# A change to a kernel

A Trainium2 kernel in Tile for eight cores. Each change is traced through the code before it is run; then its result is given, and at the end why.

## The kernel

This version passes the check below.

~~~python
import math
import ml_dtypes
import numpy as np
import concourse.bass as bass
import concourse.tile as tile
from concourse import mybir
_N_CORES = 8
BF = mybir.dt.bfloat16
F32 = mybir.dt.float32
U32 = mybir.dt.uint32
ACT = mybir.ActivationFunctionType
ALU = mybir.AluOpType
E = 16
def input_shard_spec():
    ax = ("core_a", "core_b", "hbm")
    return {"x": (ax, None, None), "ctx_2048": (ax, None, None)}
def _consts():
    bf = ml_dtypes.bfloat16
    cb = np.zeros((128, 384), np.float32)
    for h in range(8):
        g, j = h // 4, h % 4
        for ch in range(8):
            col = g * 32 + ch * 4 + j
            for d in (0, 64):
                cb[h * 8 + ch, col + d] = 1.0
                if ch < 4:
                    cb[h * 8 + ch + 4, 128 + col + d] = -1.0
                else:
                    cb[h * 8 + ch - 4, 128 + col + d] = 1.0
    cb[:, 256:384] = np.eye(128)
    inv = (1.0 / 10000.0 ** (np.arange(0, 8, 2, dtype=np.float32) / 8)).astype(np.float32)
    t = np.arange(256, dtype=np.float32)
    ct = np.zeros((128, 512 + 20), np.float32)
    for p in range(128):
        f = (t * inv[((p % 32) // 4) % 4]).astype(np.float32)
        ct[p, 0:256] = np.cos(f)
        ct[p, 256:512] = np.sin(f)
    ct[:, 512:528] = np.arange(16)
    for j in range(4):
        ct[j::4, 528 + j] = 1.0
    return cb.astype(bf), ct
def kernel(tc: tile.TileContext, ins: dict, outs: list) -> None:
    nc = tc.nc
    out = outs[0]
    x, ctx = ins["x"], ins["ctx_2048"]
    g_ = lambda n: ins["L0_ffn_" + n]
    a_ = lambda n: ins["L0_xattn_" + n]
    cb_np, ct_np = _consts()
    cb_d = nc.inline_tensor(cb_np, name="k_cb")
    ct_d = nc.inline_tensor(ct_np, name="k_ct")
    PS = bass.MemoryType.PSUM
    def wtile():
        return psC.tile([128, 512], F32, name="cps", tag="c")
    def wtileb():
        return psC.tile([128, 1024], BF, name="cpsb", tag="c")
    with (
        tc.tile_pool(name="cst", bufs=1) as cst,
        tc.tile_pool(name="wk", bufs=2) as wk,
        tc.tile_pool(name="psC", bufs=1, space=PS) as psC,
        tc.tile_pool(name="psG", bufs=1, space=PS) as psG,
        tc.tile_pool(name="psV", bufs=1, space=PS) as psV,
        tc.tile_pool(name="psY", bufs=1, space=PS) as psY,
    ):
        xv = x.rearrange("(q two) c t -> (two c) q t", two=2)
        cv_ = ctx.rearrange("(q two) c t -> (two c) q t", two=2)
        xs = cst.tile([128, 4, 256], BF, name="xs")
        cs = cst.tile([128, 4, 256], BF, name="cs")
        cb = cst.tile([128, 384], BF, name="cb")
        ct = cst.tile([128, 532], F32, name="ct")
        w4 = cst.tile([64, 4, 2, 64], BF, name="w4")
        bqk = cst.tile([64, 2], BF, name="bqk")
        bvo = cst.tile([128, 2], BF, name="bvo")
        dmy = cst.tile([128, 2], F32, name="dmy")
        wbd = cst.tile([128, 2, 2, 128], BF, name="wbd")
        nc.vector.memset(wbd[:], 0.0)
        def wld(eng, i, n):
            eng.dma_start(out=w4[:, i], in_=a_(n)[:, :].unsqueeze(1).to_broadcast((64, 2, 64)))
        wld(nc.sync, 1, "Wk")
        nc.scalar.dma_start(out=cb[:], in_=cb_d[:, :])
        nc.sync.dma_start(out=xs[:, 0, :], in_=xv[:, 0])
        nc.scalar.dma_start(out=ct[:], in_=ct_d[:, :])
        wld(nc.gpsimd, 0, "Wq")
        nc.sync.dma_start(out=cs[:, 0, :], in_=cv_[:, 0])
        with nc.allow_non_contiguous_dma(reason="small bias columns"):
            nc.sync.dma_start(out=bqk[:, 1:2], in_=a_("bk")[:].unsqueeze(1))
            nc.gpsimd.dma_start(out=bqk[:, 0:1], in_=a_("bq")[:].unsqueeze(1))
            nc.sync.dma_start(out=cs[:, 1:4, :], in_=cv_[:, 1:4])
            wld(nc.sync, 2, "Wv")
            nc.sync.dma_start(out=xs[:, 1:4, :], in_=xv[:, 1:4])
            wld(nc.gpsimd, 3, "Wo")
            for hf in range(2):
                nc.gpsimd.dma_start(out=bvo[64 * hf : 64 * hf + 64, 0:1], in_=a_("bv")[:].unsqueeze(1))
                nc.gpsimd.dma_start(out=bvo[64 * hf : 64 * hf + 64, 1:2], in_=a_("bo")[:].unsqueeze(1))
        nc.vector.memset(dmy[:], 0.0)
        nc.scalar.activation(dmy[:, 0:1], dmy[:, 1:2], ACT.Exp)
        wr = cst.tile([16, 256], BF, name="wr")
        rb = cst.tile([128, 16], BF, name="rb")
        wg = cst.tile([128, 17, 2, 128], BF, name="wg")
        wu = cst.tile([128, 17, 2, 128], BF, name="wu")
        wd = cst.tile([128, 17, 256], BF, name="wd")
        def late_loads():
            nc.sync.dma_start(out=wr[:], in_=g_("Wr")[:, :])
            nc.sync.dma_start(out=rb[:], in_=g_("bias")[:].unsqueeze(0).to_broadcast((128, 16)))
            for t_, n in ((wg, "Wg"), (wu, "Wu")):
                nc.sync.dma_start(out=t_[:, 16, :, :], in_=g_("s" + n).rearrange("(k p) i -> p k i", p=128))
            nc.sync.dma_start(out=wd[:, 16, :], in_=g_("sWd")[:, :])
            for e0 in (0, 4, 8, 12):
                for t_, n in ((wg, "Wg"), (wu, "Wu")):
                    nc.sync.dma_start(
                        out=t_[:, e0 : e0 + 4, :, :],
                        in_=g_(n)[e0 : e0 + 4].rearrange("e (k p) i -> p e k i", p=128),
                    )
                nc.sync.dma_start(out=wd[:, e0 : e0 + 4, :], in_=g_("Wd")[e0 : e0 + 4].rearrange("e i h -> i e h"))
        ident = cb[:, 256:384]
        km = [cst.tile([128, 4, 256], BF, name=f"km{q}") for q in range(4)]
        powc = cst.tile([128, 4], F32, name="powc")
        nc.gpsimd.memset(powc[:], -0.5)
        wvo = cst.tile([128, 2, 128], BF, name="wvo")
        nc.vector.memset(wvo[:], 0.0)
        bexp = cst.tile([128, 4], F32, name="bexp")
        va = cst.tile([128, 8, 2, 8, 9], BF, name="va")
        def dup(i):
            return w4[:, i].rearrange("p a b -> p (a b)")
        def prep_qk(i):
            ps = wtile()
            nc.tensor.matmul(
                ps[:, :128],
                dup(i),
                cb[:64, 0:256].rearrange("p (r d o) -> p r d o", r=2, d=2)[:, :, 0, :],
                start=True,
                stop=True,
            )
            for hf in range(2):
                sl = slice(64 * hf, 64 * hf + 64)
                nc.vector.tensor_copy(wbd[sl, i, :, sl], ps[sl, 0:128].rearrange("p (r o) -> p r o", r=2))
        def prep_bias():
            ps = wtile()
            for i in range(2):
                for r in range(2):
                    c0 = i * 2 + r
                    nc.tensor.matmul(
                        ps[:, c0 : c0 + 1], cb[:64, r * 128 : r * 128 + 128], bqk[:, i : i + 1], start=True, stop=True
                    )
            nc.vector.tensor_copy(bexp[:], ps[:, 0:4])
        def prep_vo(i):
            ps = wtile()
            nc.tensor.matmul(ps[:, 0:64], dup(2 + i), ident[:64, :64], start=True, stop=True)
            for hf in range(2):
                sl = slice(64 * hf, 64 * hf + 64)
                nc.vector.tensor_copy(wvo[sl, i, sl], ps[sl, 0:64])
        boe = cst.tile([128, 1], F32, name="boe")
        wrT = cst.tile([128, 2, 16], BF, name="wrT")
        def prep_late():
            prep_vo(1)
            ps = wtile()
            nc.tensor.matmul(ps[:, 0:1], wvo[:, 1, :], bvo[:, 0:1], start=True, stop=True)
            nc.vector.tensor_tensor(boe[:], ps[:, 0:1], bvo[:, 1:2], ALU.add)
            psb = wtileb()
            for k in range(2):
                nc.tensor.transpose(psb[:, k * 16 : k * 16 + 16], wr[:, k * 128 : k * 128 + 128], ident[:16, :16])
            nc.vector.tensor_copy(wrT[:], psb[:, 0:32].rearrange("p (k e) -> p k e", k=2))
        xn = cst.tile([128, 4, 256], BF, name="xn")
        mv1 = cst.tile([128, 4, 2], F32, name="mv1")
        rs1 = cst.tile([128, 2, 4], F32, name="rs1")
        def ln1(qs):
            q0, n = qs[0], len(qs)
            for q in qs:
                st = wk.tile([128, 6], F32, name="st1", bufs=4)
                nc.vector.bn_stats(st[:], xs[:, q, :])
                nc.vector.bn_aggr(mv1[:, q, :], st[:])
            nc.vector.tensor_scalar(rs1[:, 0, q0 : q0 + n], mv1[:, q0 : q0 + n, 1], 1e-5, None, ALU.add)
            nc.gpsimd.tensor_tensor(rs1[:, 1, q0 : q0 + n], rs1[:, 0, q0 : q0 + n], powc[:, 0:n], ALU.pow)
            for q in qs:
                nc.vector.tensor_scalar(
                    xn[:, q, :], xs[:, q, :], mv1[:, q, 0:1], rs1[:, 1, q : q + 1], ALU.subtract, ALU.mult
                )
        def v_proj(q):
            ps = wtile()
            for sh in range(2):
                nc.tensor.matmul(
                    ps[:, sh * 128 : sh * 128 + 128], cs[:, q, sh * 128 : sh * 128 + 128], wvo[:, 0, :], start=True, stop=True
                )
            for b in range(2):
                nc.vector.tensor_copy(
                    va[:, 2 * q + b, :, :, 0:8],
                    ps[:, 0:256].rearrange("p (sh b h c) -> p sh b h c", sh=2, b=2, h=8)[:, :, b],
                )
        qd = [cst.tile([128, 256], BF, name=f"qd{q}") for q in range(4)]
        def qk_proj(q, i):
            src = (xn, cs)[i]
            ps = wtile()
            for r in range(2):
                nc.tensor.matmul(
                    ps[:, r * 256 : r * 256 + 256], wbd[:, i, r, :], src[:, q, :], start=True, stop=True
                )
            tmp = wk.tile([128, 2, 256], F32, name="rot", bufs=3)
            for r in range(2):
                nc.vector.scalar_tensor_tensor(
                    tmp[:, r, :],
                    ps[:, r * 256 : r * 256 + 256],
                    bexp[:, 2 * i + r : 2 * i + r + 1],
                    ct[:, r * 256 : r * 256 + 256],
                    ALU.add,
                    ALU.mult,
                )
            eng = nc.vector if q == 0 and i == 0 else nc.gpsimd
            if i == 0:
                eng.tensor_tensor(qd[q][:], tmp[:, 0, :], tmp[:, 1, :], ALU.add)
            else:
                kd = wk.tile([128, 256], BF, name="kd", bufs=2)
                eng.tensor_tensor(kd[:], tmp[:, 0, :], tmp[:, 1, :], ALU.add)
                for j in range(4):
                    if q == 0:
                        nc.scalar.activation(km[q][:, j, :], kd[:], ACT.Copy, scale=ct[:, 528 + j : 529 + j])
                    else:
                        nc.sync.dma_start(out=km[q][j::4, j, :], in_=kd[j::4, :])
        pvs = {}
        def scores(u, psS):
            q, j, b = u // 8, (u // 2) % 4, u % 2
            s = psS.tile([128, 2, 2, 256], F32, name="s", tag="s")
            for sh in range(2):
                for g in range(2):
                    r = slice(64 * b + 32 * g, 64 * b + 32 * g + 32)
                    nc.tensor.matmul(
                        s[:, g, sh, :], km[q][r, j, sh * 128 : sh * 128 + 128], qd[q][r, :], start=True, stop=True
                    )
            p = wk.tile([128, 2, 2, 256], BF, name="p", bufs=4)
            nc.scalar.activation(p[:], s[:], ACT.Exp, scale=1.0 / math.sqrt(8.0))
            return p
        def pvmm(u, p):
            q, j, b = u // 8, (u // 2) % 4, u % 2
            if u % 8 == 0:
                pvs[q] = psV.tile([128, 2, 2, 8, 9], F32, name="pv")
            pv = pvs[q]
            for g in range(2):
                h = 4 * g + j
                for th in range(2):
                    for sh in range(2):
                        nc.tensor.matmul(
                            pv[:, b, th, h, :],
                            p[:, g, sh, th * 128 : th * 128 + 128],
                            va[:, 2 * q + b, sh, h, :],
                            start=(sh == 0),
                            stop=(sh == 1),
                        )
        def norm(q, att):
            pv = pvs.pop(q)
            rec = wk.tile([128, 2, 2, 8, 1], F32, name="rec")
            nc.vector.reciprocal(rec[:], pv[:, :, :, :, 8:9])
            for b in range(2):
                nc.vector.tensor_tensor(
                    att[:, :, b, :].rearrange("p th (h c) -> p th h c", h=8),
                    pv[:, b, :, :, 0:8],
                    rec[:, b].to_broadcast((128, 2, 8, 8)),
                    ALU.mult,
                )
        st_ = []
        for q in range(4):
            st_.append(
                dict(
                    x1=cst.tile([128, 256], F32, name=f"x1_{q}"),
                    hT=cst.tile([128, 2, 128], BF, name=f"hT_{q}"),
                    wb=cst.tile([128, 16, 128], BF, name=f"wb_{q}"),
                    ev=cst.tile([128, 8, 256], BF, name=f"ev_{q}"),
                )
            )
        def post(q, att):
            d = st_[q]
            x1, hT = d["x1"], d["hT"]
            psb = wtileb()
            for th in range(2):
                nc.tensor.transpose(
                    psb[:, th * 128 : th * 128 + 128], att[:, th, :, :].rearrange("p b o -> p (b o)"), ident
                )
            yield
            attT = wk.tile([128, 256], BF, name="attT")
            nc.vector.tensor_copy(attT[:], psb[:, 0:256])
            ps = wtile()
            nc.tensor.matmul(ps[:, 0:256], wvo[:, 1, :], attT[:], start=True, stop=True)
            yield
            nc.vector.scalar_tensor_tensor(x1[:], ps[:, 0:256], boe[:, 0:1], xs[:, q, :], ALU.add, ALU.add)
            st = wk.tile([128, 6], F32, name="st2")
            mv = wk.tile([128, 2], F32, name="mv2")
            rs = wk.tile([128, 2], F32, name="rs2")
            nc.vector.bn_stats(st[:], x1[:])
            nc.vector.bn_aggr(mv[:], st[:])
            nc.vector.tensor_scalar(rs[:, 1:2], mv[:, 1:2], 1e-5, None, ALU.add)
            nc.gpsimd.tensor_tensor(rs[:, 0:1], rs[:, 1:2], powc[:, 0:1], ALU.pow)
            yield
            hn = wk.tile([128, 256], F32, name="hn")
            hl = wk.tile([128, 2, 256], BF, name="hl")
            nc.vector.tensor_scalar(hl[:, 0, :], x1[:], mv[:, 0:1], rs[:, 0:1], ALU.subtract, ALU.mult)
            nc.gpsimd.tensor_scalar(hn[:], x1[:], mv[:, 0:1], rs[:, 0:1], ALU.subtract, ALU.mult)
            nc.gpsimd.tensor_tensor(hl[:, 1, :], hn[:], hl[:, 0, :], ALU.subtract)
            yield
            psb = wtileb()
            for l in range(2):
                for k in range(2):
                    nc.tensor.transpose(
                        psb[:, (2 * l + k) * 128 : (2 * l + k) * 128 + 128], hl[:, l, k * 128 : k * 128 + 128], ident
                    )
            yield
            hlo = wk.tile([128, 2, 128], BF, name="hlo")
            nc.vector.tensor_copy(hT[:], psb[:, 0:256].rearrange("p (k t) -> p k t", k=2))
            nc.vector.tensor_copy(hlo[:], psb[:, 256:512].rearrange("p (k t) -> p k t", k=2))
            ps = wtile()
            for k in range(2):
                nc.tensor.matmul(ps[:, 0:16], hT[:, k, :], wrT[:, k, :], start=(k == 0), stop=False)
            for k in range(2):
                nc.tensor.matmul(ps[:, 0:16], hlo[:, k, :], wrT[:, k, :], start=False, stop=(k == 1))
            yield
            lg = wk.tile([128, 16], F32, name="lg")
            nc.vector.tensor_tensor(lg[:], ps[:, 0:16], rb[:], ALU.add)
            m8 = wk.tile([128, 8], F32, name="m8")
            i8 = wk.tile([128, 8], U32, name="i8")
            i8f = wk.tile([128, 2], F32, name="i8f")
            sm = wk.tile([128, 8], F32, name="sm")
            ex = wk.tile([128, 16], F32, name="ex")
            mk = wk.tile([128, 2, 16], F32, name="mk")
            wt = wk.tile([128, 16], BF, name="wt")
            nc.vector.max(m8[:], lg[:])
            nc.vector.tensor_scalar(sm[:, 0:1], m8[:, 0:1], -1.0, None, ALU.mult)
            nc.scalar.activation(ex[:], lg[:], ACT.Exp, bias=sm[:, 0:1], accum_out=sm[:, 1:2])
            nc.scalar.activation(sm[:, 2:3], m8[:, 1:2], ACT.Exp, bias=sm[:, 0:1])
            nc.vector.max_index(i8[:], m8[:], lg[:])
            nc.vector.tensor_copy(i8f[:], i8[:, 0:2])
            nc.vector.tensor_scalar(mk[:, 0, :], ct[:, 512:528], i8f[:, 0:1], None, ALU.is_equal)
            nc.vector.scalar_tensor_tensor(mk[:, 1, :], ct[:, 512:528], i8f[:, 1:2], mk[:, 0, :], ALU.is_equal, ALU.add)
            yield
            nc.vector.scalar_tensor_tensor(sm[:, 3:4], sm[:, 1:2], 1e-9, sm[:, 2:3], ALU.mult, ALU.add)
            nc.vector.tensor_scalar(sm[:, 4:5], sm[:, 3:4], 1.0, None, ALU.add)
            nc.vector.reciprocal(sm[:, 5:6], sm[:, 4:5])
            nc.vector.scalar_tensor_tensor(wt[:], ex[:], sm[:, 5:6], mk[:, 1, :], ALU.mult, ALU.mult)
            psb = wtileb()
            nc.tensor.transpose(psb[:16, 0:128], wt[:], ident)
            yield
            wts = wk.tile([16, 128], BF, name="wts")
            nc.vector.tensor_copy(wts[:], psb[:16, 0:128])
            scr = nc.dram_tensor(f"k_scr{q}", [16, 128], BF)
            nc.sync.dma_start(out=scr[:, :], in_=wts[:])
            nc.sync.dma_start(out=d["wb"][:], in_=scr[:, :].unsqueeze(0).to_broadcast((128, 16, 128)))
        def ffn(q, psF, silu):
            d = st_[q]
            x1, hT, wb = d["x1"], d["hT"], d["wb"]
            y = psY.tile([128, 256], F32, name="y")
            order = [16] + list(range(16))
            groups = [order[0:1]] + [order[k : k + 2] for k in range(1, 17, 2)]
            for gi, es in enumerate(groups):
                n = len(es)
                gt = psF.tile([128, 512], F32, name="fps", tag="f")
                gu = gt[:].rearrange("p (a w t) -> p a w t", a=2, w=2)[:, 0:n]
                for a, e in enumerate(es):
                    for w, wt_ in ((0, wg), (1, wu)):
                        for k in range(2):
                            nc.tensor.matmul(gu[:, a, w, :], wt_[:, e, k, :], hT[:, k, :], start=(k == 0), stop=(k == 1))
                av = wk.tile([128, 2, 128], F32, name="av", bufs=3)
                bv_ = wk.tile([128, 2, 128], BF, name="bv", bufs=4)
                if silu:
                    nc.scalar.activation(av[:, 0:n], gu[:, :, 0, :], ACT.Silu)
                    nc.vector.tensor_tensor(bv_[:, 0:n], av[:, 0:n], gu[:, :, 1, :], ALU.mult)
                else:
                    th = wk.tile([128, 2, 128], F32, name="th", bufs=3)
                    nc.scalar.activation(th[:, 0:n], gu[:, :, 0, :], ACT.Tanh, scale=0.5)
                    nc.vector.scalar_tensor_tensor(av[:, 0:n], th[:, 0:n], 1.0, gu[:, :, 0, :], ALU.add, ALU.mult)
                    nc.vector.scalar_tensor_tensor(bv_[:, 0:n], av[:, 0:n], 0.5, gu[:, :, 1, :], ALU.mult, ALU.mult)
                cv = bv_
                if es[0] != 16:
                    cv = wk.tile([128, 2, 128], BF, name="cv", bufs=4)
                    eng = nc.vector if silu and gi % 2 else nc.gpsimd
                    eng.tensor_tensor(cv[:, 0:n], bv_[:, 0:n], wb[:, es[0] : es[0] + n, :], ALU.mult)
                for a, e in enumerate(es):
                    nc.tensor.matmul(
                        y[:],
                        cv[:, a, :],
                        wd[:, e, :],
                        start=(gi == 0 and a == 0),
                        stop=(gi == len(groups) - 1 and a == n - 1),
                    )
            mine = wk.tile([128, 256], BF, name="mine")
            nc.vector.tensor_tensor(mine[:], y[:], x1[:], ALU.add)
            ev = d["ev"]
            with tc.collective(replica_groups=[list(range(8))], shared_outs=[ev[:]], sems=1) as cc:
                (recv,) = cc.sems
                inc = cc.remote_dma_broadcast_einops(ev[:], mine[:], remote_sem=recv, repeat="R p f -> S p R f")
                cc.wait_inc(recv, inc, acquire=[ev[:]])
        ov = out.rearrange("(r s two) c t -> s (two c) r t", s=4, two=2)
        def store(q):
            nc.sync.dma_start(out=ov[q], in_=st_[q]["ev"][:])
        prep_qk(1)
        prep_bias()
        qk_proj(0, 1)
        ln1([0])
        prep_qk(0)
        qk_proj(0, 0)
        prep_vo(0)
        v_proj(0)
        nc.gpsimd.memset(va[:, :, :, :, 8:9], 1.0)
        for q in range(1, 4):
            nc.gpsimd.memset(km[q][:], 0.0)
        atts = [cst.tile([128, 2, 2, 64], BF, name=f"att{q}") for q in range(4)]
        def run(g):
            for _ in g:
                pass
        with tc.tile_pool(name="psS", bufs=2, space=PS) as psS:
            prev = None
            for u in range(33):
                p = scores(u, psS) if u < 32 else None
                if prev is not None:
                    pu, pp = prev
                    pvmm(pu, pp)
                    if pu % 8 == 7:
                        norm(pu // 8, atts[pu // 8])
                prev = (u, p)
                if u == 0:
                    qk_proj(1, 1)
                    ln1([1, 2, 3])
                    qk_proj(1, 0)
                    v_proj(1)
                    late_loads()
                    for q in range(2, 4):
                        qk_proj(q, 1)
                        qk_proj(q, 0)
                        v_proj(q)
                    prep_late()
            run(post(0, atts[0]))
            ffn(0, psG, False)
            run(post(1, atts[1]))
            run(post(2, atts[2]))
        with tc.tile_pool(name="psF", bufs=4, space=PS, reuse_waits="tile") as psF:
            run(post(3, atts[3]))
            ffn(1, psF, False)
            store(0)
            ffn(2, psF, True)
            store(1)
            ffn(3, psF, True)
            store(2)
            store(3)
~~~

## The check

Each version is built for the chip and then run in the instruction-level simulator with its race detector on. The run must end, and the outputs must be finite and agree with the reference within bounds. A version can fail by a data race, a semaphore race, a deadlock, NaN or inf, wrong values, a read of memory that it has not written, or a refusal by the build. The simulator fills memory that was never written with NaN and refuses most reads of bytes that still belong to an earlier tile. Tile gives a tile its slot at its first write; tiles of one tag take their slots in the order in which the code first writes them, while other ready work may be reordered; a deadlock over slots is found when the kernel is built.

## Change 1, to the kernel above

~~~diff
--- before.py
+++ after.py
@@ -78,19 +78,15 @@
         wld(nc.sync, 1, "Wk")
         nc.scalar.dma_start(out=cb[:], in_=cb_d[:, :])
         nc.sync.dma_start(out=xs[:, 0, :], in_=xv[:, 0])
+        wld(nc.scalar, 0, "Wq")
+        nc.sync.dma_start(out=cs[:, 0, :], in_=cv_[:, 0])
         nc.scalar.dma_start(out=ct[:], in_=ct_d[:, :])
-        wld(nc.gpsimd, 0, "Wq")
-        nc.sync.dma_start(out=cs[:, 0, :], in_=cv_[:, 0])
         with nc.allow_non_contiguous_dma(reason="small bias columns"):
             nc.sync.dma_start(out=bqk[:, 1:2], in_=a_("bk")[:].unsqueeze(1))
-            nc.gpsimd.dma_start(out=bqk[:, 0:1], in_=a_("bq")[:].unsqueeze(1))
-            nc.sync.dma_start(out=cs[:, 1:4, :], in_=cv_[:, 1:4])
-            wld(nc.sync, 2, "Wv")
-            nc.sync.dma_start(out=xs[:, 1:4, :], in_=xv[:, 1:4])
-            wld(nc.gpsimd, 3, "Wo")
-            for hf in range(2):
-                nc.gpsimd.dma_start(out=bvo[64 * hf : 64 * hf + 64, 0:1], in_=a_("bv")[:].unsqueeze(1))
-                nc.gpsimd.dma_start(out=bvo[64 * hf : 64 * hf + 64, 1:2], in_=a_("bo")[:].unsqueeze(1))
+            nc.sync.dma_start(out=bqk[:, 0:1], in_=a_("bq")[:].unsqueeze(1))
+        nc.sync.dma_start(out=cs[:, 1:4, :], in_=cv_[:, 1:4])
+        wld(nc.sync, 2, "Wv")
+        nc.sync.dma_start(out=xs[:, 1:4, :], in_=xv[:, 1:4])
         nc.vector.memset(dmy[:], 0.0)
         nc.scalar.activation(dmy[:, 0:1], dmy[:, 1:2], ACT.Exp)
         wr = cst.tile([16, 256], BF, name="wr")
@@ -99,6 +95,11 @@
         wu = cst.tile([128, 17, 2, 128], BF, name="wu")
         wd = cst.tile([128, 17, 256], BF, name="wd")
         def late_loads():
+            wld(nc.sync, 3, "Wo")
+            with nc.allow_non_contiguous_dma(reason="small bias columns"):
+                for hf in range(2):
+                    nc.sync.dma_start(out=bvo[64 * hf : 64 * hf + 64, 0:1], in_=a_("bv")[:].unsqueeze(1))
+                    nc.sync.dma_start(out=bvo[64 * hf : 64 * hf + 64, 1:2], in_=a_("bo")[:].unsqueeze(1))
             nc.sync.dma_start(out=wr[:], in_=g_("Wr")[:, :])
             nc.sync.dma_start(out=rb[:], in_=g_("bias")[:].unsqueeze(0).to_broadcast((128, 16)))
             for t_, n in ((wg, "Wg"), (wu, "Wu")):
@@ -113,8 +114,6 @@
                 nc.sync.dma_start(out=wd[:, e0 : e0 + 4, :], in_=g_("Wd")[e0 : e0 + 4].rearrange("e i h -> i e h"))
         ident = cb[:, 256:384]
         km = [cst.tile([128, 4, 256], BF, name=f"km{q}") for q in range(4)]
-        powc = cst.tile([128, 4], F32, name="powc")
-        nc.gpsimd.memset(powc[:], -0.5)
         wvo = cst.tile([128, 2, 128], BF, name="wvo")
         nc.vector.memset(wvo[:], 0.0)
         bexp = cst.tile([128, 4], F32, name="bexp")
@@ -132,16 +131,20 @@
             )
             for hf in range(2):
                 sl = slice(64 * hf, 64 * hf + 64)
-                nc.vector.tensor_copy(wbd[sl, i, :, sl], ps[sl, 0:128].rearrange("p (r o) -> p r o", r=2))
+                src_ = ps[sl, 0:128].rearrange("p (r o) -> p r o", r=2)
+                if hf:
+                    nc.scalar.copy(wbd[sl, i, :, sl], src_)
+                else:
+                    nc.vector.tensor_copy(wbd[sl, i, :, sl], src_)
         def prep_bias():
-            ps = wtile()
+            ps = psY.tile([128, 256], F32, name="bps", tag="y")
             for i in range(2):
                 for r in range(2):
                     c0 = i * 2 + r
                     nc.tensor.matmul(
                         ps[:, c0 : c0 + 1], cb[:64, r * 128 : r * 128 + 128], bqk[:, i : i + 1], start=True, stop=True
                     )
-            nc.vector.tensor_copy(bexp[:], ps[:, 0:4])
+            nc.scalar.copy(bexp[:], ps[:, 0:4])
         def prep_vo(i):
             ps = wtile()
             nc.tensor.matmul(ps[:, 0:64], dup(2 + i), ident[:64, :64], start=True, stop=True)
@@ -168,8 +171,8 @@
                 st = wk.tile([128, 6], F32, name="st1", bufs=4)
                 nc.vector.bn_stats(st[:], xs[:, q, :])
                 nc.vector.bn_aggr(mv1[:, q, :], st[:])
-            nc.vector.tensor_scalar(rs1[:, 0, q0 : q0 + n], mv1[:, q0 : q0 + n, 1], 1e-5, None, ALU.add)
-            nc.gpsimd.tensor_tensor(rs1[:, 1, q0 : q0 + n], rs1[:, 0, q0 : q0 + n], powc[:, 0:n], ALU.pow)
+            nc.gpsimd.tensor_scalar(rs1[:, 1, q0 : q0 + n], mv1[:, q0 : q0 + n, 1], 1e-5, -0.5, ALU.add, ALU.pow)
+            yield
             for q in qs:
                 nc.vector.tensor_scalar(
                     xn[:, q, :], xs[:, q, :], mv1[:, q, 0:1], rs1[:, 1, q : q + 1], ALU.subtract, ALU.mult
@@ -186,13 +189,16 @@
                     ps[:, 0:256].rearrange("p (sh b h c) -> p sh b h c", sh=2, b=2, h=8)[:, :, b],
                 )
         qd = [cst.tile([128, 256], BF, name=f"qd{q}") for q in range(4)]
-        def qk_proj(q, i):
-            src = (xn, cs)[i]
-            ps = wtile()
+        tmps = {}
+        def qk_mm(q, i, pool):
+            ps = pool()
             for r in range(2):
                 nc.tensor.matmul(
-                    ps[:, r * 256 : r * 256 + 256], wbd[:, i, r, :], src[:, q, :], start=True, stop=True
-                )
+                    ps[:, r * 256 : r * 256 + 256], wbd[:, i, r, :], (xn, cs)[i][:, q, :], start=True, stop=True
+                )
+            tmps[q, i] = ps
+        def qk_rot(q, i):
+            ps = tmps.pop((q, i))
             tmp = wk.tile([128, 2, 256], F32, name="rot", bufs=3)
             for r in range(2):
                 nc.vector.scalar_tensor_tensor(
@@ -203,6 +209,9 @@
                     ALU.add,
                     ALU.mult,
                 )
+            tmps[q, i, 0] = tmp
+        def qk_add(q, i):
+            tmp = tmps.pop((q, i, 0))
             eng = nc.vector if q == 0 and i == 0 else nc.gpsimd
             if i == 0:
                 eng.tensor_tensor(qd[q][:], tmp[:, 0, :], tmp[:, 1, :], ALU.add)
@@ -214,6 +223,10 @@
                         nc.scalar.activation(km[q][:, j, :], kd[:], ACT.Copy, scale=ct[:, 528 + j : 529 + j])
                     else:
                         nc.sync.dma_start(out=km[q][j::4, j, :], in_=kd[j::4, :])
+        def qk_proj(q, i):
+            qk_mm(q, i, wtile)
+            qk_rot(q, i)
+            qk_add(q, i)
         pvs = {}
         def scores(u, psS):
             q, j, b = u // 8, (u // 2) % 4, u % 2
@@ -284,8 +297,7 @@
             rs = wk.tile([128, 2], F32, name="rs2")
             nc.vector.bn_stats(st[:], x1[:])
             nc.vector.bn_aggr(mv[:], st[:])
-            nc.vector.tensor_scalar(rs[:, 1:2], mv[:, 1:2], 1e-5, None, ALU.add)
-            nc.gpsimd.tensor_tensor(rs[:, 0:1], rs[:, 1:2], powc[:, 0:1], ALU.pow)
+            nc.gpsimd.tensor_scalar(rs[:, 0:1], mv[:, 1:2], 1e-5, -0.5, ALU.add, ALU.pow)
             yield
             hn = wk.tile([128, 256], F32, name="hn")
             hl = wk.tile([128, 2, 256], BF, name="hl")
@@ -342,7 +354,7 @@
         def ffn(q, psF, silu):
             d = st_[q]
             x1, hT, wb = d["x1"], d["hT"], d["wb"]
-            y = psY.tile([128, 256], F32, name="y")
+            y = psY.tile([128, 256], F32, name="y", tag="y")
             order = [16] + list(range(16))
             groups = [order[0:1]] + [order[k : k + 2] for k in range(1, 17, 2)]
             for gi, es in enumerate(groups):
@@ -386,21 +398,30 @@
         ov = out.rearrange("(r s two) c t -> s (two c) r t", s=4, two=2)
         def store(q):
             nc.sync.dma_start(out=ov[q], in_=st_[q]["ev"][:])
-        prep_qk(1)
-        prep_bias()
-        qk_proj(0, 1)
-        ln1([0])
-        prep_qk(0)
-        qk_proj(0, 0)
-        prep_vo(0)
-        v_proj(0)
-        nc.gpsimd.memset(va[:, :, :, :, 8:9], 1.0)
-        for q in range(1, 4):
-            nc.gpsimd.memset(km[q][:], 0.0)
-        atts = [cst.tile([128, 2, 2, 64], BF, name=f"att{q}") for q in range(4)]
         def run(g):
             for _ in g:
                 pass
+        def gtile():
+            return psG.tile([128, 512], F32, name="gps", tag="f")
+        with tc.manual_schedule():
+            prep_qk(1)
+            l0 = ln1([0])
+            next(l0)
+            prep_qk(0)
+            qk_mm(0, 1, wtile)
+            prep_bias()
+            run(l0)
+            qk_mm(0, 0, gtile)
+            qk_rot(0, 1)
+            qk_rot(0, 0)
+            qk_add(0, 1)
+            qk_add(0, 0)
+            prep_vo(0)
+            nc.gpsimd.memset(va[:, :, :, :, 8:9], 1.0)
+            for q in range(1, 4):
+                nc.gpsimd.memset(km[q][:], 0.0)
+        v_proj(0)
+        atts = [cst.tile([128, 2, 2, 64], BF, name=f"att{q}") for q in range(4)]
         with tc.tile_pool(name="psS", bufs=2, space=PS) as psS:
             prev = None
             for u in range(33):
@@ -413,7 +434,7 @@
                 prev = (u, p)
                 if u == 0:
                     qk_proj(1, 1)
-                    ln1([1, 2, 3])
+                    run(ln1([1, 2, 3]))
                     qk_proj(1, 0)
                     v_proj(1)
                     late_loads()
~~~

### Trace

1. Hunks in order.
 - Loads: Wq moves to the scalar queue and bq to sync. `cs[:, 1:4]`, Wv and `xs[:, 1:4]` leave the non-contiguous block.
 - `late_loads`: Wo and four `bvo` loads arrive here, on sync.
 - `powc` and its memset go.
 - `prep_qk`: the hf=1 copy becomes `nc.scalar.copy`.
 - `prep_bias`: PSUM tile from psY tag "y", evacuated on ScalarE.
 - `ln1`: one gpsimd `tensor_scalar` (add, pow), then `yield`.
 - `qk_proj` splits into `qk_mm`, `qk_rot` and `qk_add`, with dict `tmps`.
 - `post`: the same add/pow fusion.
 - `ffn`: explicit tag "y".
 - Prologue reordered under `tc.manual_schedule()`, with `gtile` from psG tag "f"; `v_proj(0)` follows the block.
 - Loop: `run(ln1([1, 2, 3]))`.

2. Loads. `wld(nc.scalar, 0, "Wq")` writes w4[:, 0]. An HWDGE DMA may not cast; would moving Wq, bq, bv, bo and Wo off gpsimd need a cast? The passing code loads Wk, Wv and `bk` into the same BF tiles `w4` and `bqk` through sync, so sibling parameters are already bf16 in DRAM. The dtypes of bv and bo are not printed. `g_("bias")` also goes to a BF tile on sync, which makes a different dtype unlikely.

3. Non-contiguous rule. The single-element columns (`bqk[:, 1:2]`, `bqk[:, 0:1]`, `bvo`) stay inside `allow_non_contiguous_dma`. Those that left have a last dim of 256 or 64 contiguous elements; `xs[:, 0, :]` and Wk had the same innermost form outside the block. No refusal follows.

4. Late Wo and bvo: is any reader ahead in code? w4[:, 3] is read by `prep_vo(1)` through `dup(3)`, and `bvo` by the boe matmul and add. All are in `prep_late()`, called at u == 0 after `late_loads()`. The writers come first in trace order, so Tile records true RAW edges. w4[:, 2], for `prep_vo(0)`, is still loaded at the top. Closed.

5. `powc`: its former readers were the `ln1` and `post` pow instructions. Both now use the immediate -0.5. No other line names it. `rs1[:, 0]` and `rs[:, 1:2]` are no longer written; the readers use `rs1[:, 1, q : q + 1]` and `rs[:, 0:1]`, both written by the new instruction.

6. Operands of the new pow. `nc.gpsimd.tensor_scalar(rs1[:, 1, ...], mv1[..., 1], 1e-5, -0.5, ALU.add, ALU.pow)` has SBUF input and output, fp32, with GpSimd kept away from PSUM. The arithmetic is (var + 1e-5)^-0.5, as before. ALU.pow already ran on gpsimd in tensor_tensor, and gpsimd `tensor_scalar` with two ops already runs in `post`. The Trainium skill does not say whether pow is admitted in this pairing; a residual risk remains.

7. `ln1` as a generator: a forgotten driver would leave xn unwritten. `l0 = ln1([0])`, `next(l0)` runs stats and pow, and `run(l0)` runs the xn writes for q=0. `run(ln1([1, 2, 3]))` runs everything for q=1..3. There is no other caller. `run` is now defined above the manual block, before its first use.

8. `prep_qk` copies. hf=0: VectorE reads PSUM partitions 0-63; hf=1: ScalarE reads partitions 64-127, same bank. Can they collide? The Trainium skill, "PSUM — Partial Sum Buffer", places the collision at bank × 32-partition quadrant; quadrants 0-1 and 2-3 are disjoint. Tile's bank tracker serializes two engines on one bank in any case. Each writes `wbd[sl, i, :, sl]` in its own half after the wbd memset, and off-diagonal blocks keep the zeros.

9. `prep_bias`. Tile [128, 256] F32 is 1 KiB, padded to one bank, and shares tag "y" with ffn's y; bufs=1. Four matmuls with start=True write columns 0..3, each a complete result; clearing bits does not clear data. ScalarE copies columns 0:4 to bexp, a legal PSUM read. Both bqk columns are loaded by sync above. The ffn(0) y write comes far later and waits for the release.

10. PSUM total: psC 1, psG 1, psV 1 (288 fp32, 1152 B), psY 1, psS 2 × 4096 B = 4 banks. The sum is 8 as before; `gtile` is [128, 512] F32 = 2 KiB under tag "f" of psG, the same size as `fps`. No growth.

11. Manual block, slot by slot for tag "c" (one slot):
 - A = prep_qk(1), readers two copies.
 - B = prep_qk(0), first write after A's copies in code; readers two copies.
 - C = qk_mm(0,1), after B's copies; reader qk_rot(0,1).
 - D = prep_vo(0), after qk_rot(0,1); readers two vector copies.
 - E = v_proj(0), outside, after D.
 Question: does any tile need its slot before the last reader of the previous tile has been issued? Between C and D `prep_bias` (tag y), xn writes and `qk_mm(0, 0, gtile)` (tag f) use other slots; had qk_mm(0,0) taken "c", it would have waited on the later qk_rot(0,1). It takes `gtile`, so there is no such wait. Tag "f": gtile, reader qk_rot(0,0), next user ffn(0). No cycle.

12. Engine queues in the fixed order.
 - PE: prep_qk(1), prep_qk(0), qk_mm(0,1), bias, qk_mm(0,0), prep_vo(0).
 - DVE: copy A, bn_stats, bn_aggr, copy B, xn, rot(0,1), rot(0,0), add(0,0), wvo copies.
 - ACT: copy A, copy B, bexp, four km copies.
 - Pool: pow, kd add, memsets.
 xn waits on the Pool pow, itself behind only bn_aggr. rot waits on bexp from ACT, behind PE bias. km waits on Pool's kd. Every edge points backward in code order, so a head-of-queue cycle cannot form. Loads they need are traced earlier and depend on nothing in the block.

13. Data of the split. `qk_mm` stores tmps[q, i]; `qk_rot` pops it and stores tmps[q, i, 0]; `qk_add` pops that. Keys are distinct for (0,1) and (0,0), both outstanding together. "rot" has bufs=3; two are live, the third goes to qk_proj(1,1), the fourth waits on qk_add(0,1), issued earlier. bexp index 2*i + r matches c0 = i * 2 + r. wbd[:, 1] is written before qk_mm(0,1), and wbd[:, 0] before qk_mm(0,0), which also has xn[:, 0].

14. va and km. The va ones memset on column 8 now precedes `v_proj(0)`, which writes columns 0:8; disjoint bytes. The km[1..3] memsets precede the strided km DMAs of qk_proj(1..3, 1), a WAW edge Tile tracks. km[0] is fully written by four activations, j = 0..3. The pvmm readers come after both writers.

15. `tc.manual_schedule()` itself is not defined in the printed lines. Nothing printed shows it dropping dependency tracking; even if it only fixes order, steps 11 and 12 hold. The tail is untouched apart from the pow fusion and the explicit tag.

16. Weighing: no fault found. The riskiest new access is the psG tile of qk_mm(0,0) live together with the psC tile of qk_mm(0,1); `qk_mm(0, 0, gtile)` closes it by using a separate slot. Residual doubts are the gpsimd pow pairing and the manual block's builder rules. Forecast: the check passes.

Verdict before the run: it passes the check (chance of passing: 84 in 100).

### Result

The version was refused by the build.

~~~text
AssertionError: tensor_scalar on nc.gpsimd: op0=add and op1=pow must each be one of bypass, add, subtract, mult, max, min, is_equal, is_gt, is_ge, is_le, is_lt, the Pool engine's TENSOR_SCALAR op set (neuron-cc: NCC_IXCG966 "Instruction engine check failed (Pool)"; a bit-vector op pair is a Vector-engine-only form there, NCC_IBIR766). not_equal and the bit-vector ops run on nc.vector.tensor_scalar; divide, pow, mod and abs_max on neither engine's tensor_scalar
~~~

## Trying a fix

The message refuses a `tensor_scalar` on `nc.gpsimd` with `op0=add` and `op1=pow`: `pow` is outside the Pool engine's set and is available on neither engine's `tensor_scalar`. Change 1 wrote that pair in `ln1`, into `rs1[:, 1, ...]`, and again in `post`, into `rs[:, 0:1]`. Step 6 left this open as a risk; the gpsimd `tensor_scalar` calls it leaned on use subtract and mult, and the earlier `pow` was a `tensor_tensor`. The repair has to supply the power by an admitted instruction. Moving the fused call to VectorE would not do. The passing version's pair serves both places: a vector add of 1e-5, then gpsimd `tensor_tensor` with `ALU.pow` and `powc`, whose tile and memset must return. The generator, split projections and manual order stay.

~~~diff
--- before.py
+++ after.py
@@ -115,4 +115,6 @@
         ident = cb[:, 256:384]
         km = [cst.tile([128, 4, 256], BF, name=f"km{q}") for q in range(4)]
+        powc = cst.tile([128, 4], F32, name="powc")
+        nc.gpsimd.memset(powc[:], -0.5)
         wvo = cst.tile([128, 2, 128], BF, name="wvo")
         nc.vector.memset(wvo[:], 0.0)
@@ -172,5 +174,6 @@
                 nc.vector.bn_stats(st[:], xs[:, q, :])
                 nc.vector.bn_aggr(mv1[:, q, :], st[:])
-            nc.gpsimd.tensor_scalar(rs1[:, 1, q0 : q0 + n], mv1[:, q0 : q0 + n, 1], 1e-5, -0.5, ALU.add, ALU.pow)
+            nc.vector.tensor_scalar(rs1[:, 0, q0 : q0 + n], mv1[:, q0 : q0 + n, 1], 1e-5, None, ALU.add)
+            nc.gpsimd.tensor_tensor(rs1[:, 1, q0 : q0 + n], rs1[:, 0, q0 : q0 + n], powc[:, 0:n], ALU.pow)
             yield
             for q in qs:
@@ -298,5 +301,6 @@
             nc.vector.bn_stats(st[:], x1[:])
             nc.vector.bn_aggr(mv[:], st[:])
-            nc.gpsimd.tensor_scalar(rs[:, 0:1], mv[:, 1:2], 1e-5, -0.5, ALU.add, ALU.pow)
+            nc.vector.tensor_scalar(rs[:, 1:2], mv[:, 1:2], 1e-5, None, ALU.add)
+            nc.gpsimd.tensor_tensor(rs[:, 0:1], rs[:, 1:2], powc[:, 0:1], ALU.pow)
             yield
             hn = wk.tile([128, 256], F32, name="hn")
~~~

Both refused calls are replaced by instructions that the passing version already built. `powc` adds 32 bytes per partition in SBUF after padding, as before. In the manual block the vector add follows `bn_aggr` and precedes the Pool pow, so every edge still points backward in code. What remains is a fault that the refusal hid, most likely in `tc.manual_schedule()` or the shared PSUM tags, and neither looks wrong in the trace. A pass is likely. Chance of passing: 86 in 100.

The patched version passed the check.

The run confirms the split form; no run tested either site alone, and the patched version was not run on a chip. It cures the fault and gives up the add-and-pow fusion at both sites and the removal of `powc`. Two wordings are off: "calls it leaned on" is one printed call, the `hn` line, and for "Both refused calls" the message reports one; the other breaks the same rule.

## Why change 1 failed

The operation set belongs to the instruction form as well as to the engine: an op that Pool admits between two tensors may be outside its `tensor_scalar` set, whatever the shapes, slots or order. The rule comes from the build's own check. Before the change these lines were safe because the power was a `tensor_tensor`, with `powc` as its exponent tensor, and the epsilon add was an instruction of its own; an `add` is in Pool's `tensor_scalar` set too. Likely the `ln1` line was met first, since `next(l0)` emits it in the prologue, before any `post` runs.

On a chip. The build refuses this version, so no program exists and nothing reaches a chip.

The trace in hindsight. Step 6 went wrong. It quoted the deciding line and still leaned towards legality by joining two precedents, of which neither shows `pow` as a scalar-form operation. Step 16 kept the pairing only as a residual doubt and called the psG tile the riskiest access.

The printed code held a hint. The earlier version kept a four-column tile `powc` filled with -0.5 only to feed `tensor_tensor`, although a scalar immediate would have been simpler, and put the 1e-5 add in a separate VectorE instruction. That detour suggested a restriction on the scalar form, without proving it.

Step 5 accepted the removal of `powc` by checking only that no reader remained, not why the tile existed. The patched version keeps the manual block and the psG tile and passes, so the run does not contradict the other closures.

To carry over. When a change fuses an operation such as `pow` into `tensor_scalar`, on Pool or on VectorE, check each op against the set of that instruction on that engine: its use in `tensor_tensor` on the same engine does not make it legal there, and a constant tile kept only to feed the tensor form is a reason to doubt the fusion.
